# A change to a kernel

A Trainium2 kernel in raw Bass. Each change is traced through the code before it is run; then its result is given, and at the end why.

## The inputs

The reference program's inputs, by name, type and shape:

~~~text
L0_attn_hidden_states: float32 [8, 512, 128]
L0_attn_W_in: float32 [128, 256]
L0_attn_W_xproj: float32 [128, 40]
L0_attn_W_dt: float32 [8, 128]
L0_attn_b_dt: float32 [128]
L0_attn_A_log: float32 [128, 16]
L0_attn_D: float32 [128]
L0_attn_W_out: float32 [256, 128]
L0_attn_K_x: float32 [128, 1, 4]
L0_attn_b_x: float32 [128]
L0_attn_K_z: float32 [128, 1, 4]
L0_attn_b_z: float32 [128]
L0_ffn_router_w: float32 [16, 128]
L0_ffn_bias: float32 [16]
L0_ffn_gate_w: float32 [16, 128, 128]
L0_ffn_up_w: float32 [16, 128, 128]
L0_ffn_down_w: float32 [16, 128, 128]
L0_ffn_sh_gate_w: float32 [128, 256]
L0_ffn_sh_up_w: float32 [128, 256]
L0_ffn_sh_down_w: float32 [256, 128]
~~~

## The kernel

This version passes the check below. Parts that the changes do not touch are left out, as marked.

~~~python
import numpy as np
import concourse.bass as bass
from concourse import mybir
from collections import namedtuple
from contextlib import ExitStack
FP32 = mybir.dt.float32
F32R = mybir.dt.float32r
ALU = mybir.AluOpType
ACT = mybir.ActivationFunctionType
AX = mybir.AxisListType
P = 128
D = 128
BATCH, SEQ = 8, 512
TT = SEQ // P
Q = 32
E, NSH = 16, 2
NE = E + NSH
BLOCKS = BATCH * NE
GROUPS, TOP_EXPERTS, TOP_GROUPS = 4, 4, 2
EPG = E // GROUPS
ROUTE_SCALE = 2.5
NS, RANK, TAPS = 16, 8, 4
EPS = 1e-5
LAG = 4
ACTS = 3
C_SLOTS = 8
PARTS = 2
PAIRS = NS // 2
ALL_PAIRS = BATCH * PAIRS
RING = 4
SUM_LAG = 3
# ... lines 32 to 34 left out
def need(eng, sem, n):
    if n > 0:
        eng.wait_ge(sem, n)
class Steps:
    def __init__(self, eng, sem, base):
        self.eng, self.sem, self.base, self.n = eng, sem, base, 0
    def do(self, ins):
        ins.then_inc(self.sem, 1)
        self.n += 1
    def settle(self):
        need(self.eng, self.sem, self.base + self.n)
def program(nc, x_in, w_in, w_xproj, w_dt, b_dt, a_log, d_skip, w_out, k_x, b_x, k_z, b_z,
            router_w, route_bias, gate_w, up_w, down_w, sh_gate_w, sh_up_w, sh_down_w, out):
    ctx = ExitStack()
    with ctx:
        def sb(name, shape, dt=FP32):
            return ctx.enter_context(nc.sbuf_tensor(name, shape, dt))
        x_sb = sb("x_sb", [P, BATCH, TT, D])
        ident = sb("ident", [P, P])
# ... lines 54 to 63 left out
        bank = [ctx.enter_context(nc.psum_tensor(f"bank{n}", [P, 2, SEQ], FP32)) for n in range(4)]
# ... lines 65 to 67 left out
        before = sb("before", [P, GROUPS, GROUPS])
# ... lines 69 to 74 left out
        with nc.sbuf_tensor("states", [P, 2, 2, SEQ], FP32) as states:
            pass
        act_hi = sb("act_hi", [P, LAG, SEQ], F32R)
        with nc.sbuf_tensor("z_third", [P, SEQ], FP32) as z_third:
            pass
        act_lo = sb("act_lo", [P, LAG, SEQ], F32R)
        out_t = sb("out_t", [P, SEQ])
# ... lines 82 to 84 left out
        c_dram = nc.dram_tensor("c_dram", (2, BATCH, E, SEQ), FP32, kind="Internal").ap()
        c2_dram = nc.dram_tensor("c2_dram", (BATCH, NS, SEQ), FP32, kind="Internal").ap()
# ... lines 87 to 135 left out
        f1.after, f2.mamba = mamba, mamba
        with nc.Block() as block:
            @block.sync
            def _(sp):
                setup.load(sp)
                f1.load_weights_of_rows(sp)
                mamba.load_c(sp)
                f2.load_weights_of_rows(sp)
# ... lines 144 to 183 left out
            def _(dve):
# ... lines 185 to 193 left out
                for g, _ in enumerate(mamba.dve_pairs(dve)):
                    if g == 1:
                        f1.dve_last(dve, mamba.y_acc)
                    for _ in range(FRONT_DVE.get(g, 0)):
                        next(front)
                for _ in front:
                    pass
                tail = mamba.dve_tail(dve)
                for g, _ in enumerate(f2.dve_blocks(dve)):
                    if g == 1:
                        next(tail)
                f2.dve_last(dve, f2.misc)
            @block.tensor
            def _(pe):
                f1.pe_front(pe)
                head = mamba.pe_head(pe)
                for g, _ in enumerate(f1.pe_blocks(pe)):
                    if g in (37, 38):
                        setup.pe_delta_weight(pe, g - 37, f1)
# ... lines 213 to 223 left out
                        next(tail)
                        next(tail)
                    if g == 1:
                        next(tail)
                f2.pe_last(pe)
HEAD_DVE = (101, 102, 104, 126, 127, 129, 134, 135, 136, 137)
HEAD_POOL = (102, 127, 129)
HEAD_ACT = (105, 106, 109, 113, 117, 120, 124, 125, 128, 131, 132, 133, 135, 137)
HEAD_PE = (108, 111, 112, 115, 116, 119, 122, 123, 127, 130, 133, 134)
FRONT_DVE = {41: 1, 43: 1, 45: 1, 54: 2, 55: 2, 56: 2, 57: 2, 58: 2, 59: 1, 60: 1, 61: 1, 62: 1}
FRONT_POOL = (44, 58)
FRONT_ACT = (46, 48, 50, 52, 54, 56)
FRONT_PE = (49, 51, 52)
class Setup:
    CHUNKS = [(0, NSH), (NSH, 6), (6, 10), (10, 14), (14, NE)]
    SELECTS = 1 + PARTS
    def __init__(self, nc, ctx, m):
        self.nc, self.m = nc, m
        def sem(name):
            return ctx.enter_context(nc.semaphore(name))
        self.x_loaded = [sem("x_first"), sem("x_second"), sem("x_rest")]
        self.router_loaded, self.bias_loaded, self.small_loaded = (
            sem("router_loaded"), sem("bias_loaded"), sem("small_loaded"))
        self.experts_loaded = [sem(f"experts_loaded{n}") for n in range(len(self.CHUNKS))]
        self.idents, self.selects, self.consts, self.halves = (
            sem("idents"), sem("selects"), sem("consts"), sem("halves"))
        self.selector_done, self.edges = sem("selector_done"), sem("edges")
        self.hi_done, self.lo_done = sem("hi_done"), [sem(f"lo_done{n}") for n in range(len(self.CHUNKS))]
        self.taps_done, self.xp_pe, self.xp_act = sem("taps_done"), sem("xp_pe"), sem("xp_act")
        self.a_step = sem("a_step")
    def load(self, sp):
        m = self.m
        x_sb, stage, x_in = m["x_sb"], m["stage"], m["x_in"]
        def load_x(a, b, done):
            sp.dma_start(x_sb[:, a:b], x_in[a:b].rearrange("b (t p) d -> p b t d", p=P)).then_inc(done, 16)
        load_x(0, 1, self.x_loaded[0])
        sp.dma_start(m["router_sb"][:, 0:E], m["router_w"]).then_inc(self.router_loaded, 16)
        for n, ((a, b), done) in enumerate(zip(self.CHUNKS, self.experts_loaded)):
            if a == 0:
# ... lines 263 to 267 left out
            for part, src in enumerate(srcs):
                sp.dma_start(stage[:, a:b, part, :], src).then_inc(done, 16)
            if n == 0:
                load_x(1, 2, self.x_loaded[1])
# ... lines 272 to 282 left out
        for dst, src in small:
            sp.dma_start(dst, src).then_inc(self.small_loaded, 16)
        self.small = 16 * len(small)
    def wait_small(self, eng):
        eng.wait_ge(self.small_loaded, self.small)
    def wait_row(self, eng, row):
        eng.wait_ge(self.x_loaded[min(row, 2)], 16)
# ... lines 290 to 311 left out
    def low_part(self, engine, queue, n):
        a, b = self.CHUNKS[n]
        flat = lambda v: v[:, a:b].rearrange("p e n c -> p (e n c)")
        queue.wait_ge(self.hi_done, n + 1)
        engine.tensor_tensor(flat(self.m["w_lo"]), flat(self.m["stage"]),
                             flat(self.m["w_hi"]).bitcast(FP32), ALU.subtract).then_inc(self.lo_done[n], 1)
    def pool_low_parts(self, pool):
        for n in (1, 2):
            self.low_part(self.nc.gpsimd, pool, n)
    def dve_low_part(self, dve, n):
        self.low_part(self.nc.vector, dve, n)
    def pe_wait_parts(self, pe, k):
        for n, (a, _) in enumerate(self.CHUNKS):
            if k == a:
                pe.wait_ge(self.lo_done[n], 1)
    def act_high_parts(self, ae, n):
        a, b = self.CHUNKS[n]
        ae.wait_ge(self.experts_loaded[n], 48)
        self.nc.scalar.activation(self.m["w_hi"][:, a:b], self.m["stage"][:, a:b], ACT.Copy
                                  ).then_inc(self.hi_done, 1)
    def act_selector(self, ae):
        m = self.m
        ae.wait_ge(self.selects, self.SELECTS)
        self.nc.scalar.activation(m["sel_n"][:], m["sel_n_row"][:], ACT.Copy).then_inc(self.selector_done, 1)
    def pool_taps(self, pool, n):
        m = self.m
        h, k = divmod(n, TAPS)
        self.wait_small(pool)
        self.nc.gpsimd.tensor_tensor(m["w_tap"][:, h, k, :], m["w_in_sb"][:, h, :], m["taps_row"][:, h, :, k],
                                     ALU.mult).then_inc(self.taps_done, 1)
# ... lines 342 to 354 left out
    def pe_delta_weight(self, pe, step, f1):
        nc, m = self.nc, self.m
        if step == 0:
            self.wait_small(pe)
            f1.onto_misc(pe, self.xp_act, 1)
            nc.tensor.transpose(f1.misc[0:RANK, 0:P], m["w_xp"][:, 0:RANK], m["ident"][:, :]).then_inc(self.xp_pe, 1)
        else:
            f1.onto_misc(pe, self.xp_act, 2)
            nc.tensor.matmul(f1.misc[:, 0:P], m["w_xp_t"][:, :], m["w_dt_sb"][:, :], start=True,
                             stop=True).then_inc(self.xp_pe, 1)
    def act_delta_weight(self, ae, step, misc):
        nc, m = self.nc, self.m
        ae.wait_ge(self.xp_pe, step + 1)
        dst, src = (m["w_xp_t"][:, :], misc[0:RANK, 0:P]) if step == 0 else (m["w_delta"][:, :], misc[:, 0:P])
        nc.scalar.activation(dst, src, ACT.Copy).then_inc(self.xp_act, 1)
    def act_decay_rates(self, ae):
        nc, m = self.nc, self.m
        self.wait_small(ae)
        nc.scalar.activation(m["a_neg"][:, :], m["a_log_sb"][:, :], ACT.Exp).then_inc(self.a_step, 1)
        ae.wait_ge(self.a_step, 1)
        nc.scalar.mul(m["a_neg"][:, :], m["a_neg"][:, :], -1.0).then_inc(self.a_step, 1)
class Norm:
    ROW_STEPS = 2 * TT
    def __init__(self, nc, ctx, m):
        self.nc, self.m = nc, m
        def sem(name):
            return ctx.enter_context(nc.semaphore(f"norm_{name}"))
        self.step, self.mv_ready, self.var_ready, self.rstd_ready = (
            sem("step"), sem("mv_ready"), sem("var_ready"), sem("rstd_ready"))
        self.shift_ready, self.xn_ready, self.xt_ready = sem("shift_ready"), sem("xn_ready"), sem("xt_ready")
    def dve_stats(self, dve, r):
        nc, m = self.nc, self.m
        q, steps = r % 2, Steps(dve, self.step, r * TT)
        for t in range(TT):
            steps.do(nc.vector.bn_stats(m["stats"][:, q, t, :], m["x_sb"][:, r % BATCH, t, :]))
    def dve_aggregate(self, dve, r):
        nc, m = self.nc, self.m
        dve.wait_ge(self.step, (r + 1) * TT)
        for t in range(TT):
            last = nc.vector.bn_aggr(m["mean_var"][:, r % 2, t, :], m["stats"][:, r % 2, t, :])
        last.then_inc(self.mv_ready, 1)
    def pool_root(self, pool, r, rows):
        nc, m = self.nc, self.m
        q = slice(r % 2, r % 2 + rows)
        pool.wait_ge(self.mv_ready, r + rows)
        need(pool, self.xn_ready, r - 2 + rows)
        nc.gpsimd.tensor_scalar(m["var_eps"][:, q, :], m["mean_var"][:, q, :, 1], EPS, None, ALU.add
                                ).then_inc(self.var_ready, rows)
        pool.wait_ge(self.var_ready, r + rows)
        nc.gpsimd.tensor_tensor(m["rstd"][:, q, :], m["var_eps"][:, q, :], m["minus_half"][:, q, :], ALU.pow
                                ).then_inc(self.rstd_ready, rows)
    def dve_shift(self, dve, r, rows):
        nc, m = self.nc, self.m
        q = slice(r % 2, r % 2 + rows)
        dve.wait_ge(self.rstd_ready, r + rows)
        nc.vector.scalar_tensor_tensor(m["shift"][:, q, :], m["mean_var"][:, q, :, 0], -1.0, m["rstd"][:, q, :],
                                       ALU.mult, ALU.mult).then_inc(self.shift_ready, rows)
    def act_apply(self, ae, r):
        nc, m = self.nc, self.m
        q = r % 2
        ae.wait_ge(self.shift_ready, r + 1)
        need(ae, self.xt_ready, r - 1)
        for t in range(TT):
            last = nc.scalar.activation(m["xn"][:, q, t, :], m["x_sb"][:, r % BATCH, t, :], ACT.Identity,
                                        scale=m["rstd"][:, q, t:t + 1], bias=m["shift"][:, q, t:t + 1])
        last.then_inc(self.xn_ready, 1)
    def pe_transpose(self, pe, r, dst):
        nc, m = self.nc, self.m
        pe.wait_ge(self.xn_ready, r + 1)
        for t in range(TT):
            last = nc.tensor.transpose(dst[:, t * P:(t + 1) * P], m["xn"][:, r % 2, t, :], m["ident"][:, :])
        last.then_inc(self.xt_ready, 1)
Prep = namedtuple("Prep", "apply turn copy logits scores route")
SLOW = Prep((6, 7), (8, 10), (9, 11), 13, 14, {15 + n: 1 for n in range(14)})
QUICK = Prep((5, 6), (7, 9), (8, 10), 12, 13, {14 + n: 2 for n in range(7)})
class Ffn:
    FIRST_STEPS, ROUTE_STEPS = 27, 25
    STORED = 16 * P // Q
    PAIRED = {2: 9, 4: 37, 6: 73}, {2: 1, 4: 37, 6: 73}
    def __init__(self, nc, ctx, m, p, setup, norm, c_dram, out):
        self.nc, self.m, self.p, self.setup, self.norm = nc, m, p, setup, norm
        self.c_dram, self.out, self.first = c_dram, out, p * 2 * BATCH
        bank = m["bank"]
        self.h_bank, self.u_bank, self.s_bank = bank[0], bank[1], bank[2]
        self.acc, self.misc = bank[3][:, 0, :], bank[3][:, 1, :]
        self.misc_reader = None
        self.mamba = self.after = None
        def sem(name):
            return ctx.enter_context(nc.semaphore(f"f{p + 1}_{name}"))
        self.h_ready, self.u_ready, self.sg_ready, self.w_done = (
            sem("h_ready"), sem("u_ready"), sem("sg_ready"), sem("w_done"))
        self.act_ready, self.hi_ready, self.lo_ready, self.down_done = (
            sem("act_ready"), sem("hi_ready"), sem("lo_ready"), sem("down_done"))
        self.acc_read, self.ot_ready, self.x_added = sem("acc_read"), sem("ot_ready"), sem("x_added")
        self.xt_copied, self.logits_ready, self.tanh_ready, self.score_ready = (
            sem("xt_copied"), sem("logits_ready"), sem("tanh_ready"), sem("score_ready"))
        self.x_hi_ready, self.x_lo_ready, self.turned = sem("x_hi_ready"), sem("x_lo_ready"), sem("turned")
        self.comb_ready, self.ct_turned, self.ct_stored = sem("comb_ready"), sem("ct_turned"), sem("ct_stored")
        self.c_loaded = [sem(f"c_loaded{n}") for n in range(C_SLOTS)]
        self.route_step = sem("route_step")
        self.stored = sem("stored") if out is not None else None
        self.spread_ready = sem("spread_ready") if out is None else None
        self.scratch = self.s_bank[:, 1, :] if out is None else self.acc
    def route_score(self, r, rows):
        nt = rows * TT
        if r == 0:
            return self.scratch[:, 0:nt * Q].rearrange("p (t e) -> p t e", t=nt)
        return self.m["score"][:, TT * (r % 2):TT * (r % 2) + nt]
    def step_of(self, g):
        for r, at in reversed(self.PAIRED[self.p].items()):
            if at <= g < at + 2 * NE:
                return r, g - at
        return None, None
    def steps_of(self, r):
        return QUICK if self.p == 0 and r == 2 else SLOW
    def rows_before(self, r):
        if self.p:
            return r // 2
        return r if r < 2 else 1 + r // 2
    def load_weights_of_rows(self, sp):
        m = self.m
        rows = None if self.out is None else self.out.rearrange("b (t p) d -> b p t d", p=P)
        c_parts = self.c_dram.rearrange("b e (t k) -> b t e k", k=P)
        def store_row(r):
            sp.wait_ge(self.ct_turned, r + 1)
            for t in range(TT):
                sp.dma_start(c_parts[r, t], m["c_rows"][t * Q:t * Q + E, r % 2]).then_inc(self.ct_stored, 16)
        store_row(0)
        for r in range(BATCH):
            sp.wait_ge(self.ct_stored, self.STORED * (r + 1))
            for e in range(2 if self.p == 0 and r == 0 else 0, E):
                if self.mamba and r == 0 and e < C_SLOTS:
                    sp.wait_ge(self.mamba.mul_done, ALL_PAIRS - RING + e // 2 + 1)
                need(sp, self.w_done, r * E + e - C_SLOTS + 1)
                sp.dma_start(m["c_ring"][:, e % C_SLOTS, :], self.c_dram[r, e].partition_broadcast(P)
                             ).then_inc(self.c_loaded[e % C_SLOTS], 16)
                if e == 4 and r % 2 == 0 and r >= 2:
                    store_row(r + 1)
                if rows is not None and r and e == E - 4:
                    sp.wait_ge(self.x_added, r)
                    sp.dma_start(rows[r - 1], m["x_sb"][:, r - 1]).then_inc(self.stored, 16)
            if r == 0 or r % 2 and r + 1 < BATCH:
                store_row(r + 1)
        if rows is not None:
            sp.wait_ge(self.x_added, BATCH)
            sp.dma_start(rows[BATCH - 1], m["x_sb"][:, BATCH - 1]).then_inc(self.stored, 16)
            sp.wait_ge(self.stored, 16 * BATCH)
    def pool_low_x(self, pool, r):
        m, q = self.m, r % 2
        pool.wait_ge(self.x_hi_ready, r + 1)
        self.nc.gpsimd.tensor_tensor(m["x_lo"][:, q], m["xt"][:, q], m["x_hi"][:, q].bitcast(FP32),
                                     ALU.subtract).then_inc(self.x_lo_ready, 1)
    def pool_front(self, pool):
        self.norm.pool_root(pool, self.first, 1)
        self.norm.pool_root(pool, self.first + 1, 1)
        self.pool_low_x(pool, 0)
    def pool_front_pieces(self, pool):
        self.norm.pool_root(pool, self.first, 2)
        yield
        self.pool_low_x(pool, 0)
        yield
# ... lines 516 to 532 left out
    def act_copy_xt(self, ae, r):
        nc, m = self.nc, self.m
        ae.wait_ge(self.norm.xt_ready, self.first + r + 1)
        need(ae, self.x_lo_ready, r - 1)
        nc.scalar.activation(m["xt"][:, r % 2], self.misc, ACT.Copy).then_inc(self.xt_copied, 1)
    def act_high_x(self, ae, r):
        nc, m = self.nc, self.m
        ae.wait_ge(self.xt_copied, r + 1)
        nc.scalar.activation(m["x_hi"][:, r % 2], m["xt"][:, r % 2], ACT.Copy).then_inc(self.x_hi_ready, 1)
    def act_scores(self, ae, r, rows):
        nc, m = self.nc, self.m
        b, cols = self.rows_before(r), slice(P * (r % 2), P * (r % 2 + rows))
        flat = lambda v: v[:].rearrange("p r k -> p (r k)")[:, cols]
        ae.wait_ge(self.logits_ready, b + 1)
        nc.scalar.activation(flat(m["th"]), self.misc[:, 0:rows * P], ACT.Tanh, scale=0.5).then_inc(self.tanh_ready, 1)
        ae.wait_ge(self.tanh_ready, b + 1)
        if r > 1:
            ae.wait_ge(self.turned, b)
        nc.scalar.activation(flat(m["score_rows"]), flat(m["th"]), ACT.Copy, scale=0.5, bias=0.5
                             ).then_inc(self.score_ready, 1)
    def act_read_acc(self, ae, i):
        ae.wait_ge(self.down_done, (i + 1) * NE)
        need(ae, self.ot_ready, i)
        self.nc.scalar.activation(self.m["out_t"][:, :], self.acc, ACT.Copy, scale=0.5).then_inc(self.acc_read, 1)
    def act_front(self, ae):
        norm, setup = self.norm, self.setup
        self.nc.scalar.preload_act_table_set("silu_and_others")
        norm.act_apply(ae, self.first)
        self.act_copy_xt(ae, 0)
        self.act_high_x(ae, 0)
        setup.act_high_parts(ae, 0)
        self.act_scores(ae, 0, 1)
        norm.act_apply(ae, self.first + 1)
        setup.act_high_parts(ae, 1)
    def act_front_pieces(self, ae):
        norm = self.norm
        norm.act_apply(ae, self.first)
        yield
        norm.act_apply(ae, self.first + 1)
        yield
        self.act_copy_xt(ae, 0)
        yield
        self.act_copy_xt(ae, 1)
        yield
        self.act_scores(ae, 0, 2)
        yield
        self.act_high_x(ae, 0)
        yield
    def act_blocks(self, ae):
        nc, m, norm = self.nc, self.m, self.norm
        if self.p:
            nc.scalar.preload_act_table_set("silu_and_others")
        for i in range(BATCH):
            for k in range(NE):
# ... lines 587 to 592 left out
                else:
                    if self.mamba and g == NSH:
                        ae.wait_ge(self.mamba.y_ready, BATCH)
                    if self.mamba and g == NSH + 1:
                        ae.wait_ge(self.mamba.x_added, BATCH)
                    need(ae, self.w_done, i * E + k - NSH - 1)
                    if self.p == 0 and g == 5:
# ... lines 600 to 604 left out
                    need(ae, self.down_done, j - LAG + 1)
                    if self.mamba and j in (0, 2):
                        ae.wait_ge(self.mamba.sum_done, ALL_PAIRS - RING + 1 + j // 2)
                    nc.scalar.activation(m["act_hi"][:, j % LAG], m["act"][:, j % ACTS], ACT.Copy
                                         ).then_inc(self.hi_ready, 1)
                if i and k == LAG - 1:
                    self.act_read_acc(ae, i - 1)
                if self.p == 0 and g == 1:
                    self.act_copy_xt(ae, 1)
                if self.p == 0 and g == 5:
                    self.act_scores(ae, 1, 1)
                r, step = self.step_of(g)
                at = self.steps_of(r)
                if step in at.apply:
                    norm.act_apply(ae, self.first + r + at.apply.index(step))
                if step in at.copy:
                    self.act_copy_xt(ae, r + at.copy.index(step))
                if step == at.scores:
                    self.act_scores(ae, r, 2)
                if k == 6 and i + 1 < BATCH:
                    self.act_high_x(ae, i + 1)
                yield
    def act_last(self, ae):
        self.act_read_acc(ae, BATCH - 1)
    def dve_route(self, dve, r, rows):
        nc, m = self.nc, self.m
        b, nt = self.rows_before(r), rows * TT
        tiles = slice(TT * (r % 2), TT * (r % 2) + nt)
        s = Steps(dve, self.route_step, self.FIRST_STEPS + (b - 1) * self.ROUTE_STEPS if b else 0)
        (biased, pair_sum, g_score, g_ge, g_gt, masked, top8, above, tied, n_above, tie_at, picked, total) = (
            m[n][:, 0:nt * m[n].shape[1] // (2 * TT)] for n in (
                "biased pair_sum g_score g_ge g_gt masked top8 above tied n_above tie_at picked total").split())
        g_rank, g_in = m["g_rank"][:, 0:nt * GROUPS], m["g_in"][:, 0:nt * GROUPS]
# ... lines 638 to 654 left out
        cols = slice(P * (r % 2), P * (r % 2 + rows))
# ... lines 656 to 681 left out
        s.do(nc.vector.tensor_tensor(g_ge, g_ge, m["before"][:].unsqueeze(1).broadcast_to([P, nt, GROUPS, GROUPS]),
                                     ALU.mult))
# ... lines 684 to 743 left out
    def dve_front(self, dve):
        norm, setup = self.norm, self.setup
        for r in range(2):
            setup.wait_row(dve, r)
            norm.dve_stats(dve, r)
            norm.dve_aggregate(dve, r)
            norm.dve_shift(dve, r, 1)
        setup.dve_low_part(dve, 0)
        dve.wait_ge(setup.bias_loaded, 16)
        dve.wait_ge(setup.idents, 4)
        for _ in self.dve_route(dve, 0, 1):
            pass
    def dve_front_pieces(self, dve):
        norm = self.norm
        for r in range(2):
            norm.dve_stats(dve, self.first + r)
            norm.dve_aggregate(dve, self.first + r)
            yield
        norm.dve_shift(dve, self.first, 2)
        yield
        yield from self.dve_route(dve, 0, 2)
    def dve_add(self, dve, i, src):
        m = self.m
        dve.wait_ge(self.ot_ready, i + 1)
        self.nc.vector.tensor_tensor(m["x_sb"][:, i], m["x_sb"][:, i], src.rearrange("p (t d) -> p t d", t=TT),
                                     ALU.add).then_inc(self.x_added, 1)
    def dve_last(self, dve, src):
        self.dve_add(dve, BATCH - 1, src)
    def dve_blocks(self, dve):
        nc, m, norm = self.nc, self.m, self.norm
        routing = self.dve_route(dve, 1, 1) if self.p == 0 else None
        for i in range(BATCH):
            for k in range(NE):
                g, e = i * NE + k, k - NSH
                dve.wait_ge(self.sg_ready, g + 1)
                if k >= NSH:
                    w = i * E + e
                    silu, weight = self.s_bank[:, g % 2], m["c_ring"][:, e % C_SLOTS, :]
                    if self.p == 0 and w < 2:
                        silu, weight = m["sg"][:, g % 2], (self.misc, self.acc)[w]
                        dve.wait_ge(self.spread_ready, w + 1)
                    else:
                        skipped = 1 if self.p == 0 and e % C_SLOTS < 2 else 0
                        dve.wait_ge(self.c_loaded[e % C_SLOTS], 16 * (w // C_SLOTS + 1 - skipped))
                    need(dve, self.act_ready, g - 1)
                    nc.vector.tensor_tensor(m["sg"][:, g % 2], silu, weight,
                                            ALU.mult).then_inc(self.w_done, 1)
                dve.wait_ge(self.u_ready, g + 1)
                if k >= NSH:
                    dve.wait_ge(self.w_done, w + 1)
                need(dve, self.lo_ready, g - ACTS + 1)
                nc.vector.tensor_tensor(m["act"][:, g % ACTS], m["sg"][:, g % 2], self.u_bank[:, g % 2],
                                        ALU.mult).then_inc(self.act_ready, 1)
                r, step = self.step_of(g)
                if i and k == 6:
                    self.dve_add(dve, i - 1, self.misc)
                if self.p == 0 and 6 <= g < 14:
                    next(routing, None)
                    if g < 11:
                        next(routing, None)
                if g == 9 and self.p == 0:
                    self.setup.wait_row(dve, 2)
                if step in (0, 1):
                    norm.dve_stats(dve, self.first + r + step)
                if step in (1, 2):
                    norm.dve_aggregate(dve, self.first + r + step - 1)
                if step == 4:
                    norm.dve_shift(dve, self.first + r, 2)
                if step is not None:
                    route = self.steps_of(r).route
                    if step == min(route):
                        routing = self.dve_route(dve, r, 2)
                    for _ in range(route.get(step, 0)):
                        next(routing, None)
                yield
    def onto_misc(self, pe, sem, n):
        if self.misc_reader:
            pe.wait_ge(*self.misc_reader)
        self.misc_reader = sem, n
    def pe_transpose_xn(self, pe, r):
        self.onto_misc(pe, self.xt_copied, r + 1)
        self.norm.pe_transpose(pe, self.first + r, self.misc)
    def pe_logits(self, pe, r, rows):
        nc, m = self.nc, self.m
        self.onto_misc(pe, self.tanh_ready, self.rows_before(r) + 1)
        pe.wait_ge(self.xt_copied, r + rows)
        for n in range(rows * TT):
            q, t = n // TT, n % TT
            last = nc.tensor.matmul(self.misc[t * Q:(t + 1) * Q, q * P:(q + 1) * P], m["router_sb"][:, :],
                                    m["xt"][:, (r + q) % 2, t * P:(t + 1) * P], start=True, stop=True)
        last.then_inc(self.logits_ready, 1)
    def pe_spread_first(self, pe):
        self.onto_misc(pe, self.w_done, 1)
        pe.wait_ge(self.ct_turned, 1)
        for e, dst in enumerate((self.misc, self.acc)):
            for t in range(TT):
                last = self.nc.tensor.matmul(dst[:, t * P:(t + 1) * P],
                                             self.m["ident"][:, t * Q + e:t * Q + e + 1].broadcast_to([P, P]),
                                             self.m["c_rows"][:, 0], start=True, stop=True)
            last.then_inc(self.spread_ready, 1)
    def pe_down(self, pe, j):
        nc, m = self.nc, self.m
        i, k = divmod(j, NE)
        pe.wait_ge(self.lo_ready, j + 1)
        if k == 0:
            need(pe, self.acc_read, i)
            if self.p == 0 and i == 0:
                pe.wait_ge(self.w_done, 2)
            if self.mamba and i == 0:
                pe.wait_ge(self.mamba.rows_copied, 2 * BATCH)
        hi, lo = m["w_hi"][:, k, 2, :], m["w_lo"][:, k, 2, :]
        first, last = k == 0, k == NE - 1
        nc.tensor.matmul(self.acc, hi, m["act_hi"][:, j % LAG], start=first, stop=False, skip_group_check=True)
        nc.tensor.matmul(self.acc, lo, m["act_hi"][:, j % LAG], start=False, stop=False, skip_group_check=True)
        nc.tensor.matmul(self.acc, hi, m["act_lo"][:, j % LAG], start=False, stop=last,
                         skip_group_check=True).then_inc(self.down_done, 1)
    def pe_transpose_out(self, pe, i, dst):
        nc, m = self.nc, self.m
        pe.wait_ge(self.acc_read, i + 1)
        for t in range(TT):
            last = nc.tensor.transpose(dst[:, t * P:(t + 1) * P], m["out_t"][:, t * P:(t + 1) * P], m["ident"][:, :])
        last.then_inc(self.ot_ready, 1)
    def pe_product(self, pe, dst, n, g):
        nc, m = self.nc, self.m
        i, k = divmod(g, NE)
        x_hi, x_lo = m["x_hi"][:, i % 2], m["x_lo"][:, i % 2]
        if k == 0:
            pe.wait_ge(self.x_hi_ready, i + 1)
        nc.tensor.matmul(dst, m["w_hi"][:, k, n, :], x_hi, start=True, stop=False)
        nc.tensor.matmul(dst, m["w_lo"][:, k, n, :], x_hi, start=False, stop=False)
        if k == 0:
            pe.wait_ge(self.x_lo_ready, i + 1)
        return nc.tensor.matmul(dst, m["w_hi"][:, k, n, :], x_lo, start=False, stop=True)
    def pe_front(self, pe):
        pe.wait_ge(self.setup.idents, 4)
        self.pe_transpose_xn(pe, 0)
        pe.wait_ge(self.setup.router_loaded, 16)
        self.pe_logits(pe, 0, 1)
    def pe_front_pieces(self, pe):
        mamba = self.mamba
        pe.wait_ge(mamba.soft_act, mamba.SQUARES + (BATCH - 2) * mamba.ACT_SOFT + 2)
        self.pe_transpose_xn(pe, 0)
        yield
        self.pe_transpose_xn(pe, 1)
        yield
        self.pe_logits(pe, 0, 2)
        yield
    def pe_blocks(self, pe):
        for i in range(BATCH):
            for k in range(NE):
                g = i * NE + k
                if self.p == 0 and i == 0:
                    self.setup.pe_wait_parts(pe, k)
                if self.mamba and g == 0:
                    pe.wait_ge(self.mamba.scan_done, ALL_PAIRS - 1)
                need(pe, self.sg_ready, g - 1)
                self.pe_product(pe, self.h_bank[:, g % 2], 0, g).then_inc(self.h_ready, 1)
                if i and k < LAG:
                    self.pe_down(pe, g - LAG)
                if self.mamba and g == 0:
                    pe.wait_ge(self.mamba.scan_done, ALL_PAIRS)
                need(pe, self.act_ready, g - 1)
                self.pe_product(pe, self.u_bank[:, g % 2], 1, g).then_inc(self.u_ready, 1)
                if k >= LAG:
                    self.pe_down(pe, g - LAG)
                if self.p == 0 and g == 1:
                    self.pe_transpose_xn(pe, 1)
                if self.p == 0 and g == 2:
                    self.pe_spread_first(pe)
                if self.p == 0 and g == 4:
                    self.pe_logits(pe, 1, 1)
                if i and k == 5:
                    self.onto_misc(pe, self.x_added, i)
                    self.pe_transpose_out(pe, i - 1, self.misc)
                r, step = self.step_of(g)
                at = self.steps_of(r)
                if step in at.turn:
                    self.pe_transpose_xn(pe, r + at.turn.index(step))
                if step == at.logits:
                    self.pe_logits(pe, r, 2)
                yield
    def pe_last(self, pe):
        for j in range(BLOCKS - LAG, BLOCKS):
            self.pe_down(pe, j)
        self.onto_misc(pe, self.x_added, BATCH)
        self.pe_transpose_out(pe, BATCH - 1, self.misc)
class Mamba:
    ACT_SOFT, POOL_SOFT = 11, 5
    SQUARES = 7
    SOFT_PIECES = (0, 0, 0, 2, 2, 2, 0, 0)
    def __init__(self, nc, ctx, m, setup, norm, c_dram, f1):
        self.nc, self.m, self.setup, self.norm, self.c_dram, self.f1 = nc, m, setup, norm, c_dram, f1
        bank = m["bank"]
        self.b_bank = bank[0], bank[1]
        self.y_acc, self.misc = bank[2][:, 0, :], bank[2][:, 1, :]
        self.front = bank[3]
        room = m["stage"][:].rearrange("p a b c -> p (a b c)")
        size = 2 * SEQ
        self.decay = room[:, 0:RING * size].rearrange("p (a s l) -> p a s l", a=RING, s=2)
        self.staged = room[:, RING * size:(RING + 2) * size].rearrange("p (a s l) -> p a s l", a=2, s=2)
        assert (RING + 2) * size + SEQ <= NE * 3 * P
        sg, act = m["sg"], m["act"]
        last = room[:, (RING + 2) * size:(RING + 2) * size + SEQ]
        self.soft_bufs = sg[:, 0], sg[:, 1], act[:, 0], (sg[:, 0], act[:, 1], m["out_t"][:, :], last)
        s, d = self.staged, self.decay
        self.first_bufs = s[:, 0, 0], s[:, 0, 1], s[:, 1, 0], (s[:, 0, 0], s[:, 1, 1], d[:, 3, 0], d[:, 3, 1])
        self.bc_rows = m["bc_rows"]
        self.z_rows = m["z"][:, 0], m["z"][:, 1], m["z_third"][:, :]
        def sem(name):
            return ctx.enter_context(nc.semaphore(f"mb_{name}"))
        self.xt_copied, self.conv_x, self.conv_z = sem("xt_copied"), sem("conv_x"), sem("conv_z")
        self.u_gated, self.z_gated, self.raw_copied = sem("u_gated"), sem("z_gated"), sem("raw_copied")
        self.bc_ready, self.dt_ready = sem("bc_ready"), sem("dt_ready")
        self.rows_copied, self.parts_ready, self.c_stored = sem("rows_copied"), sem("parts_ready"), sem("c_stored")
        self.c_loaded = [sem(f"c_loaded{n}") for n in range(RING)]
        self.soft_act, self.soft_mul, self.du_ready = sem("soft_act"), sem("soft_mul"), sem("du_ready")
        self.b_ready, self.decay_ready, self.zeroed = sem("b_ready"), sem("decay_ready"), sem("zeroed")
        self.in_done, self.scan_done, self.mul_done, self.sum_done = (
            sem("in_done"), sem("scan_done"), sem("mul_done"), sem("sum_done"))
        self.y_ready, self.out_ready, self.x_added = sem("y_ready"), sem("out_ready"), sem("x_added")
    def state(self, g):
        n = g % RING
        if n >= 2:
            return self.staged[:, n - 2]
        return self.m["states"][:, n]
    def load_c(self, sp):
        m = self.m
        for i in range(BATCH):
# ... lines 972 to 983 left out
    def pool_low_rows(self, pool, r):
        pool.wait_ge(self.rows_copied, 2 * (r + 1))
        low = self.m["bc_parts"][0:2 * NS, r % 2, :]
        self.nc.gpsimd.tensor_tensor(low, self.bc_rows[0:2 * NS, :], low.bitcast(FP32),
                                     ALU.subtract).then_inc(self.parts_ready, 1)
# ... lines 989 to 1004 left out
    def pool_head(self, pool):
        self.norm.pool_root(pool, BATCH, 2)
        yield
        self.norm.pool_root(pool, BATCH + 2, 2)
        yield
        self.pool_low_rows(pool, 0)
        yield
# ... lines 1012 to 1029 left out
    def act_copy_xt(self, ae, r, src):
        ae.wait_ge(self.norm.xt_ready, BATCH + r + 1)
        need(ae, self.conv_z, r)
        self.nc.scalar.activation(self.m["x_pad"][:, 1:SEQ + 1], src, ACT.Copy).then_inc(self.xt_copied, 1)
    def act_raw(self, ae, r, h, src):
        ae.wait_ge(self.conv_z if h else self.conv_x, r + 1)
        dst = self.z_rows[r] if h else self.m["u"][:, r]
        self.nc.scalar.activation(dst, src, ACT.Copy).then_inc(self.raw_copied, 1)
    def act_gelu_first_u(self, ae):
        m = self.m
        ae.wait_ge(self.raw_copied, 3)
        self.nc.scalar.activation(m["u"][:, 0:2], m["u"][:, 0:2], ACT.Gelu, bias=m["b_x_sb"][:, 0:1]).then_inc(self.u_gated, 2)
        self.nc.scalar.preload_act_table_set("silu_and_others")
# ... lines 1043 to 1055 left out
    def act_parts(self, ae, r, src):
        nc, m = self.nc, self.m
        ae.wait_ge(self.bc_ready, r + 1)
        need(ae, self.parts_ready, r)
        need(ae, self.c_stored, 16 * r)
        nc.scalar.activation(m["bc_parts"][0:4 * NS, r % 2, :], src[0:4 * NS, :], ACT.Copy
                             ).then_inc(self.rows_copied, 1)
        nc.scalar.activation(self.bc_rows[0:4 * NS, :], src[0:4 * NS, :], ACT.Copy).then_inc(self.rows_copied, 1)
    def act_soft(self, ae, r, src, then=None):
# ... lines 1065 to 1069 left out
        s.do(nc.scalar.activation(absolute, src, ACT.Abs, bias=m["b_dt_sb"][:, 0:1]))
        s.do(nc.scalar.activation(relu, src, ACT.Relu, bias=m["b_dt_sb"][:, 0:1]))
# ... lines 1072 to 1074 left out
        s.do(nc.scalar.activation(e, absolute, ACT.Exp, scale=-1.0))
# ... lines 1076 to 1092 left out
    def act_decays(self, ae, g):
        nc, m = self.nc, self.m
        i, n = divmod(g, PAIRS)
        need(ae, self.scan_done, g - RING + 1)
        if n == 0:
            ae.wait_ge(self.soft_mul, (i + 1) * self.POOL_SOFT)
        if g < RING:
            ae.wait_ge(self.zeroed, 1 if g < RING - 1 else 2)
        for s in range(2):
            nc.scalar.activation(self.decay[:, g % RING, s, 1:SEQ], m["delta"][:, i % 2, 1:SEQ], ACT.Exp,
                                 scale=m["a_neg"][:, 2 * n + s:2 * n + s + 1]).then_inc(self.decay_ready, 1)
    def act_head(self, ae):
        misc = self.f1.misc
# ... lines 1106 to 1194 left out
    def dve_input(self, dve, g):
        nc, m = self.nc, self.m
        i, n = divmod(g, PAIRS)
        if n == 0:
            dve.wait_ge(self.du_ready, i + 1)
        dve.wait_ge(self.b_ready, g + 1)
        b = self.b_bank[g % 2][:]
        nc.vector.tensor_tensor(b, m["du"][:, i % 2].unsqueeze(1).broadcast_to([P, 2, SEQ]), b,
                                ALU.mult).then_inc(self.in_done, 1)
    def dve_skip_term(self, dve, i):
        m = self.m
        dve.wait_ge(self.sum_done, (i + 1) * PAIRS)
        need(dve, self.out_ready, i)
        self.nc.vector.scalar_tensor_tensor(m["y_sb"][:, :], m["u"][:, i % 3], m["d_sb"][:, 0:1], self.y_acc, ALU.mult,
                                            ALU.add).then_inc(self.y_ready, 1)
    def dve_add(self, dve, i):
        m = self.m
        dve.wait_ge(self.out_ready, i + 1)
        self.nc.vector.tensor_tensor(m["x_sb"][:, i], m["x_sb"][:, i], self.misc.rearrange("p (t d) -> p t d", t=TT),
                                     ALU.add).then_inc(self.x_added, 1)
    def dve_pairs(self, dve):
        nc, norm = self.nc, self.norm
# ... lines 1217 to 1219 left out
        for i in range(BATCH):
            for n in range(PAIRS):
# ... lines 1222 to 1225 left out
                if g < 2:
                    dve.wait_ge(self.f1.down_done, BLOCKS - 2 + 2 * g)
                nc.vector.tensor_tensor_scan(flat(self.state(g)), flat(self.decay[:, g % RING]),
                                             flat(self.b_bank[g % 2][:]), 0.0, ALU.mult, ALU.add
# ... lines 1230 to 1236 left out
                    if n == 3:
                        norm.dve_shift(dve, BATCH + i + 3, 2)
                if i and n == 2:
                    self.dve_skip_term(dve, i - 1)
                if i and n == 5:
                    self.dve_add(dve, i - 1)
                yield
    def dve_tail(self, dve):
        self.dve_skip_term(dve, BATCH - 1)
        self.dve_add(dve, BATCH - 1)
        yield
    def pe_conv(self, pe, r, h, taps, dst):
        nc, m = self.nc, self.m
        pe.wait_ge(self.xt_copied, r + 1)
        for k in taps:
            last = nc.tensor.matmul(dst, m["w_tap"][:, h, k, :], m["x_pad"][:, k:k + SEQ],
                                    start=(k == 0), stop=(k == TAPS - 1))
        if TAPS - 1 in taps:
            last.then_inc(self.conv_z if h else self.conv_x, 1)
    def pe_bc(self, pe, r, dst):
        m = self.m
        pe.wait_ge(self.u_gated, r + 1)
        self.nc.tensor.matmul(dst[0:4 * NS, :], m["w_bc"][:].rearrange("p a b -> p (a b)"), m["u"][:, r % 3],
                              start=True, stop=True).then_inc(self.bc_ready, 1)
    def pe_delta(self, pe, r, dst):
        m = self.m
        self.nc.tensor.matmul(dst, m["w_delta"][:, :], m["u"][:, r % 3], start=True,
                              stop=True).then_inc(self.dt_ready, 1)
    def pe_spread(self, pe, g):
        m = self.m
        i, n = divmod(g, PAIRS)
        need(pe, self.scan_done, g - 1)
        if n == 0:
            pe.wait_ge(self.parts_ready, i + 1)
        for s in range(2):
            last = self.nc.tensor.matmul(self.b_bank[g % 2][:, s, :], m["sel_n"][:, 2 * n + s:2 * n + s + 1].broadcast_to([P, P]),
                                         m["bc_parts"][:, i % 2, :], start=True, stop=True)
        last.then_inc(self.b_ready, 1)
    def pe_add_states(self, pe, g):
        i, n = divmod(g, PAIRS)
        if g == 0:
            pe.wait_ge(self.f1.x_added, BATCH)
        if n == 0:
            need(pe, self.y_ready, i)
        pe.wait_ge(self.mul_done, g + 1)
        for s in range(2):
            last = self.nc.tensor.matmul(self.y_acc, self.m["ident"][:, :], self.state(g).rearrange(
                "p s l -> p s l")[:, s, :], start=(n == 0 and s == 0), stop=(n == PAIRS - 1 and s == 1), skip_group_check=True)
        last.then_inc(self.sum_done, 1)
    def pe_project_out(self, pe, i, tiles):
        nc, m = self.nc, self.m
        pe.wait_ge(self.y_ready, i + 1)
        pe.wait_ge(self.z_gated, i + 1)
        for t in tiles:
            cols = slice(t * P, (t + 1) * P)
            nc.tensor.matmul(self.misc[:, cols], m["y_sb"][:, cols], m["w_out_sb"][:, 0, :], start=True, stop=False)
            last = nc.tensor.matmul(self.misc[:, cols], self.z_rows[i % 3][:, cols], m["w_out_sb"][:, 1, :], start=False,
                                    stop=True)
        if TT - 1 in tiles:
            last.then_inc(self.out_ready, 1)
    def pe_first_conv(self, pe, r, h):
        self.f1.onto_misc(pe, self.raw_copied, 2 * r + h + 1)
        self.pe_conv(pe, r, h, [0, 1], self.f1.misc)
        yield
        self.pe_conv(pe, r, h, [2, 3], self.f1.misc)
        yield
    def pe_head(self, pe):
        f1, misc = self.f1, self.f1.misc
# ... lines 1305 to 1371 left out
    def pe_tail(self, pe):
        for g in range(ALL_PAIRS - SUM_LAG, ALL_PAIRS):
            self.pe_add_states(pe, g)
            yield
        pe.wait_ge(self.x_added, BATCH - 1)
        self.pe_project_out(pe, BATCH - 1, range(TT))
        yield
_INS = ["L0_attn_hidden_states", "L0_attn_W_in", "L0_attn_W_xproj", "L0_attn_W_dt", "L0_attn_b_dt",
# ... lines 1380 to 1382 left out
_COLUMNS = {"L0_attn_b_dt", "L0_attn_D", "L0_attn_b_x", "L0_attn_b_z"}
def kernel(**inputs):
# ... lines 1385 to 1388 left out
    for name in _INS:
# ... lines 1390 to 1398 left out
        args.append(nc.dram_tensor(f"in_{name}", a.shape, mybir.dt.from_np(a.dtype), kind="ExternalInput").ap())
    args.append(nc.dram_tensor("out_0", (BATCH, SEQ, D), FP32, kind="ExternalOutput").ap())
# ... lines 1401 to 1404 left out
~~~

## The check

Each version is built for the chip and then run in the instruction-level simulator with its race detector on. The run must end, and the outputs must be finite and agree with the reference within bounds. A version can fail by a data race, a semaphore race, a deadlock, NaN or inf, wrong values, a read of memory that it has not written, or a refusal by the build. The simulator fills memory that was never written with NaN and refuses most reads of bytes that still belong to an earlier tile.

## Change 1, to the kernel above

~~~diff
--- before.py
+++ after.py
@@ -200,7 +200,7 @@
                     pass
                 tail = mamba.dve_tail(dve)
                 for g, _ in enumerate(f2.dve_blocks(dve)):
-                    if g == 1:
+                    if g < 2:
                         next(tail)
                 f2.dve_last(dve, f2.misc)
             @block.tensor
@@ -230,7 +230,7 @@
 HEAD_POOL = (102, 127, 129)
 HEAD_ACT = (105, 106, 109, 113, 117, 120, 124, 125, 128, 131, 132, 133, 135, 137)
 HEAD_PE = (108, 111, 112, 115, 116, 119, 122, 123, 127, 130, 133, 134)
-FRONT_DVE = {41: 1, 43: 1, 45: 1, 54: 2, 55: 2, 56: 2, 57: 2, 58: 2, 59: 1, 60: 1, 61: 1, 62: 1}
+FRONT_DVE = {41: 1, 43: 1, 45: 1, 54: 2, 55: 2, 56: 2, 57: 2, 58: 1, 59: 1, 60: 1, 61: 1, 62: 1}
 FRONT_POOL = (44, 58)
 FRONT_ACT = (46, 48, 50, 52, 54, 56)
 FRONT_PE = (49, 51, 52)
@@ -430,13 +430,15 @@
 class Ffn:
     FIRST_STEPS, ROUTE_STEPS = 27, 25
     STORED = 16 * P // Q
-    PAIRED = {2: 9, 4: 37, 6: 73}, {2: 1, 4: 37, 6: 73}
+    HALVES = slice(0, SEQ // 2), slice(SEQ // 2, SEQ)
+    PAIRED = {2: 9, 4: 37, 6: 73}, {2: 6, 4: 37, 6: 73}
     def __init__(self, nc, ctx, m, p, setup, norm, c_dram, out):
         self.nc, self.m, self.p, self.setup, self.norm = nc, m, p, setup, norm
         self.c_dram, self.out, self.first = c_dram, out, p * 2 * BATCH
         bank = m["bank"]
         self.h_bank, self.u_bank, self.s_bank = bank[0], bank[1], bank[2]
         self.acc, self.misc = bank[3][:, 0, :], bank[3][:, 1, :]
+        self.last_banks = self.misc, self.h_bank[:, 0, :]
         self.misc_reader = None
         self.mamba = self.after = None
         def sem(name):
@@ -468,8 +470,6 @@
     def steps_of(self, r):
         return QUICK if self.p == 0 and r == 2 else SLOW
     def rows_before(self, r):
-        if self.p:
-            return r // 2
         return r if r < 2 else 1 + r // 2
     def load_weights_of_rows(self, sp):
         m = self.m
@@ -496,9 +496,11 @@
             if r == 0 or r % 2 and r + 1 < BATCH:
                 store_row(r + 1)
         if rows is not None:
-            sp.wait_ge(self.x_added, BATCH)
-            sp.dma_start(rows[BATCH - 1], m["x_sb"][:, BATCH - 1]).then_inc(self.stored, 16)
-            sp.wait_ge(self.stored, 16 * BATCH)
+            for n in range(2):
+                tiles = slice(n * TT // 2, (n + 1) * TT // 2)
+                sp.wait_ge(self.x_added, BATCH + n)
+                sp.dma_start(rows[BATCH - 1][:, tiles], m["x_sb"][:, BATCH - 1, tiles]).then_inc(self.stored, 16)
+            sp.wait_ge(self.stored, 16 * (BATCH + 1))
     def pool_low_x(self, pool, r):
         m, q = self.m, r % 2
         pool.wait_ge(self.x_hi_ready, r + 1)
@@ -574,7 +576,7 @@
         yield
         self.act_copy_xt(ae, 1)
         yield
-        self.act_scores(ae, 0, 2)
+        self.act_scores(ae, 0, 1)
         yield
         self.act_high_x(ae, 0)
         yield
@@ -611,7 +613,7 @@
                     self.act_read_acc(ae, i - 1)
                 if self.p == 0 and g == 1:
                     self.act_copy_xt(ae, 1)
-                if self.p == 0 and g == 5:
+                if g == (3 if self.p else 5):
                     self.act_scores(ae, 1, 1)
                 r, step = self.step_of(g)
                 at = self.steps_of(r)
@@ -625,7 +627,14 @@
                     self.act_high_x(ae, i + 1)
                 yield
     def act_last(self, ae):
-        self.act_read_acc(ae, BATCH - 1)
+        if self.out is None:
+            self.act_read_acc(ae, BATCH - 1)
+            return
+        ae.wait_ge(self.down_done, BLOCKS)
+        ae.wait_ge(self.ot_ready, BATCH - 1)
+        for cols in self.HALVES:
+            self.nc.scalar.activation(self.m["out_t"][:, cols], self.acc[:, cols], ACT.Copy, scale=0.5
+                                      ).then_inc(self.acc_read, 1)
     def dve_route(self, dve, r, rows):
         nc, m = self.nc, self.m
         b, nt = self.rows_before(r), rows * TT
@@ -761,17 +770,23 @@
             yield
         norm.dve_shift(dve, self.first, 2)
         yield
-        yield from self.dve_route(dve, 0, 2)
+        yield from self.dve_route(dve, 0, 1)
     def dve_add(self, dve, i, src):
         m = self.m
         dve.wait_ge(self.ot_ready, i + 1)
         self.nc.vector.tensor_tensor(m["x_sb"][:, i], m["x_sb"][:, i], src.rearrange("p (t d) -> p t d", t=TT),
                                      ALU.add).then_inc(self.x_added, 1)
     def dve_last(self, dve, src):
-        self.dve_add(dve, BATCH - 1, src)
+        if self.out is None:
+            self.dve_add(dve, BATCH - 1, src)
+            return
+        for n, cols in enumerate(self.HALVES):
+            x = self.m["x_sb"][:, BATCH - 1].rearrange("p t d -> p (t d)")[:, cols]
+            dve.wait_ge(self.ot_ready, BATCH + n)
+            self.nc.vector.tensor_tensor(x, x, self.last_banks[n][:, 0:SEQ // 2], ALU.add).then_inc(self.x_added, 1)
     def dve_blocks(self, dve):
         nc, m, norm = self.nc, self.m, self.norm
-        routing = self.dve_route(dve, 1, 1) if self.p == 0 else None
+        routing = self.dve_route(dve, 1, 1)
         for i in range(BATCH):
             for k in range(NE):
                 g, e = i * NE + k, k - NSH
@@ -797,6 +812,10 @@
                 r, step = self.step_of(g)
                 if i and k == 6:
                     self.dve_add(dve, i - 1, self.misc)
+                if self.p and 4 <= g < 14:
+                    next(routing, None)
+                    if g < 8:
+                        next(routing, None)
                 if self.p == 0 and 6 <= g < 14:
                     next(routing, None)
                     if g < 11:
@@ -857,6 +876,13 @@
         nc.tensor.matmul(self.acc, lo, m["act_hi"][:, j % LAG], start=False, stop=False, skip_group_check=True)
         nc.tensor.matmul(self.acc, hi, m["act_lo"][:, j % LAG], start=False, stop=last,
                          skip_group_check=True).then_inc(self.down_done, 1)
+    def pe_transpose_last(self, pe):
+        nc, m = self.nc, self.m
+        for n, (dst, cols) in enumerate(zip(self.last_banks, self.HALVES)):
+            pe.wait_ge(self.acc_read, BATCH + n)
+            for t in range(TT // 2):
+                last = nc.tensor.transpose(dst[:, t * P:(t + 1) * P], m["out_t"][:, cols][:, t * P:(t + 1) * P], m["ident"][:, :])
+            last.then_inc(self.ot_ready, 1)
     def pe_transpose_out(self, pe, i, dst):
         nc, m = self.nc, self.m
         pe.wait_ge(self.acc_read, i + 1)
@@ -886,7 +912,7 @@
         yield
         self.pe_transpose_xn(pe, 1)
         yield
-        self.pe_logits(pe, 0, 2)
+        self.pe_logits(pe, 0, 1)
         yield
     def pe_blocks(self, pe):
         for i in range(BATCH):
@@ -910,7 +936,7 @@
                     self.pe_transpose_xn(pe, 1)
                 if self.p == 0 and g == 2:
                     self.pe_spread_first(pe)
-                if self.p == 0 and g == 4:
+                if g == (2 if self.p else 4):
                     self.pe_logits(pe, 1, 1)
                 if i and k == 5:
                     self.onto_misc(pe, self.x_added, i)
@@ -926,7 +952,7 @@
         for j in range(BLOCKS - LAG, BLOCKS):
             self.pe_down(pe, j)
         self.onto_misc(pe, self.x_added, BATCH)
-        self.pe_transpose_out(pe, BATCH - 1, self.misc)
+        self.pe_transpose_last(pe)
 class Mamba:
     ACT_SOFT, POOL_SOFT = 11, 5
     SQUARES = 7
@@ -1243,6 +1269,7 @@
                 yield
     def dve_tail(self, dve):
         self.dve_skip_term(dve, BATCH - 1)
+        yield
         self.dve_add(dve, BATCH - 1)
         yield
     def pe_conv(self, pe, r, h, taps, dst):
~~~

### Trace

1. Hunks in order.
- DVE tail: `next(tail)` now at g = 0 and 1; `dve_tail` gains a yield between skip term and add.
- `FRONT_DVE[58]` 2 to 1.
- `HALVES`; `PAIRED` for p = 1 starts pair 2 at g = 6 instead of 1.
- `last_banks` = `misc` (bank[3][:,1]) and `h_bank[:,0]` (bank[0]).
- `rows_before` loses its p = 1 branch: 0, 1, 2, 3, 4 for r = 0, 1, 2, 4, 6.
- Final store in two halves, waits `x_added` 8 and 9, `stored` 144.
- f2 front: `act_scores`, `dve_route` and `pe_logits` for row 0 only; row 1 moves into the blocks (PE g = 2, ACT g = 3, DVE g = 4..13).
- `act_last` and `dve_last` split into halves only when `out` is set.
- `pe_transpose_last` is new; `pe_last` calls it.

2. Who calls `pe_last`. `act_last` and `dve_last` branch on `self.out is None`; `pe_last` has no such branch and always calls `pe_transpose_last`. The only printed call is `f2.pe_last(pe)`. Lines 213 to 223 of the tensor block and `pe_between`/`pe_pairs` are left out, so how f1's last row is transposed is not printed. The printed lines bear on it: `f1.dve_last(dve, mamba.y_acc)` adds from `y_acc` (bank[2]), while `pe_last` in the passing code writes `self.misc` (bank[3]). `pe_last` therefore cannot be the producer for f1's last add; `pe_transpose_out` takes a `dst` and stays in place. f1's path is unaltered.

3. f2's last row, counts. `acc_read` is 7 after rows 0..6; the two halves bring it to 8 and 9, and `pe_transpose_last` waits 8 and 9. `ot_ready` is 7, then 8, 9; `dve_last` waits 8, 9. `x_added` is 7, then 8, 9; SP waits 8, 9. `stored`: 7 stores plus 2 gives 144 = 16·9. All waits can be met.

4. Last row, banks. ACT reads `acc` (bank[3][:,0]) twice after `down_done` 144, PE writes `misc`, a different 2 KiB bank. `out_t` rewrite: `ae.wait_ge(self.ot_ready, 7)` covers row 6's transposes. First half into `misc`: `onto_misc` waits on the earlier reader; the last set was at i = 7, k = 5, `(x_added, 7)`, as pair 6 ends its misc use by g = 87. Row 6's add is thus done. Second half into `h_bank[:,0]`: who read it last? Block g = 142, by ACT's silu and possibly DVE. PE's `pe_down(143)` waits `lo_ready` 144, which follows `act_ready` 144 and `sg_ready` 144, so those reads are complete. DVE reads `misc` while PE writes bank[0]: no collision. Half n holds tiles 2n, 2n+1, matching columns 256n.. of flattened `x_sb` and the store's `tiles`.

5. Tail split. `dve_tail` now yields twice and `next(tail)` runs twice: no exhaustion. The skip term moves to after block 0; it waits `sum_done` 64, and PE runs two `next(tail)` before the `g == 1` case, in a partly hidden loop. In the passing code the PE tail has four pieces: three `pe_add_states`, one projection. If PE's third add came only after its block 1, does DVE block PE? PE block 1 waits `sg_ready` ≥ 0 and `act_ready` ≥ 0, nothing from DVE block 1, so `sum_done` 64 arrives regardless. `act_hi` j = 2 waits `sum_done` 62 only. No cycle.

6. Front pieces. `FRONT_DVE` sum falls by one; leftover pieces are drained by `for _ in front: pass`. Could the sum exceed the pieces? Old sum 3+10+4 = 17, new 16. Pieces are 3 plus the yields of `dve_route`, whose body is mostly left out. The `SLOW` route gives 14 steps for a route with b > 0; f1's row 1 gets 8+5 = 13 calls; the new f2 row 1 gets 10+4 = 14. A b = 0 route with 14 yields gives 17, with 13 gives 16. Both admit 16 calls.

7. `route_step` base. With rows = 1, b = 0 for row 0 uses `FIRST_STEPS` = 27, then 27 + 25(b−1). In the passing code f2 ran (0, rows 2) with 27 steps and f1 ran (0, 1) with 27, and f1 ran (1, 1) and pairs with 25, so the step count follows b, not rows. f2's new sequence (0,1), (1,1), (2,2), (4,2), (6,2) has the same bases as f1's.

8. Row 1 logits at g = 2 into `misc` (bank[3][:,1]). `onto_misc` waits the earlier reader `(tanh_ready, 1)`, and sets `(tanh_ready, 2)`. `xt[:,1]` was copied in the front, `xt_copied` 2 is waited. Does the mamba tail use bank[3]? `pe_project_out` writes mamba's `misc`, bank[2][:,1]. `act_scores(1,1)` at g = 3: b = 1, waits `logits_ready` 2, writes columns 128..256 of `th` and `score_rows`, disjoint from row 0's columns, and skips `turned` for r = 1. Were these columns still read by f1's last route? That finished before mamba ran. For r = 2, `turned` ≥ 2 covers rows 0 and 1, provided one increment per route, which is in hidden lines.

9. Overlap of routing with pair 2. Row 1 routes on g = 4..13; pair 2 starts at g = 6, route begins at step 15, g = 21, so `routing` is replaced only after 14 calls. Pair 2: stats g = 6, 7 overwrite `stats`/`mean_var` slots 0, 1, last read in the front. `act_apply` at g = 12, 13 waits `xt_ready`. `act_copy_xt(2)` at g = 15 writes `xt[:,0]` after `x_lo_ready` 1; `act_copy_xt(3)` at g = 17 writes `xt[:,1]` and waits `x_lo_ready` 2, from `pool_low_x(1)`, which follows `act_high_x(1)` at g = 6. The row 1 logits' read of `xt[:,1]` is ordered by ACT's wait on `logits_ready` 2 at g = 3. Turns at g = 14, 16, logits g = 19, scores g = 20; at g = 23 `onto_misc` waits `tanh_ready` 3, met at g = 20. Route ends at g = 34, before row 2's first weight use at g = 38.

10. SP. `store_row(1)` after row 0's loads waits `ct_turned` 2, now reached by g = 13. Row 0's load e = 15 needs `w_done` 8 (g = 9), so nothing DVE needs before g = 13 sits behind it. `store_row(2)` waits `ct_turned` 3; row 2's loads are needed at g = 38, after g = 34. `rows_before` changes counts in the hidden part of `dve_route`; those lines are left out. `route_score` for r = 0 uses `acc` as scratch, 4·32 columns, in the front; row 1 uses `score[:, 4:8]` in SBUF, written by its own route. Pair 2's stats read `x_sb` rows 2, 3, added earlier on DVE, with waits in between on later DVE results.

11. Weighing. Counts in the split ending agree, banks are disjoint, and no wait cycle appears in printed lines. Open points lie in hidden code: f1's last transposes, the pool schedule under the shifted `PAIRED`, and the route's yield count. The riskiest new access is PE's write to `h_bank[:,0]`, closed by `pe.wait_ge(self.lo_ready, j + 1)` in `pe_down(143)`. The forecast is a pass.

Verdict before the run: it passes the check (chance of passing: 70 in 100).

### Result

The version passed the check. It also gave the right result on a Trainium2 chip.

## Why change 1 passed

A near version failed with a data race:

~~~text
PsumBankConflict: PSUM bank conflict (core 0): DVE READ(bank3) and the earlier PE WRITE(bank3) both use PSUM bank 7, partitions 0-31, and nothing orders them: the earlier instruction is PE instruction #3226 and engine DVE is only synchronized with PE instructions through #3224.
Prior Instruction I-12397 :  PE Matmult out=[dt.float32@bank3_set+896:[[1024, 128], [1, 128]]] in=[dt.float32@ident_set:[[128, 128], [1, 128]], dt.float32@out_t_set+384:[[512, 128], [1, 128]]] start_tensor_calc=True stop_tensor_calc=True is_transpose=True tile_size=(128, 128) tile_position=(0, 0)  update:S[f2_ot_ready]++1
[cut]
~~~

From that version to this one:

~~~diff
--- before.py
+++ after.py
@@ -439,4 +439,5 @@
         self.h_bank, self.u_bank, self.s_bank = bank[0], bank[1], bank[2]
         self.acc, self.misc = bank[3][:, 0, :], bank[3][:, 1, :]
+        self.last_banks = self.misc, self.h_bank[:, 0, :]
         self.misc_reader = None
         self.mamba = self.after = None
@@ -783,5 +784,5 @@
             x = self.m["x_sb"][:, BATCH - 1].rearrange("p t d -> p (t d)")[:, cols]
             dve.wait_ge(self.ot_ready, BATCH + n)
-            self.nc.vector.tensor_tensor(x, x, src[:, cols], ALU.add).then_inc(self.x_added, 1)
+            self.nc.vector.tensor_tensor(x, x, self.last_banks[n][:, 0:SEQ // 2], ALU.add).then_inc(self.x_added, 1)
     def dve_blocks(self, dve):
         nc, m, norm = self.nc, self.m, self.norm
@@ -876,10 +877,10 @@
         nc.tensor.matmul(self.acc, hi, m["act_lo"][:, j % LAG], start=False, stop=last,
                          skip_group_check=True).then_inc(self.down_done, 1)
-    def pe_transpose_last(self, pe, dst):
-        nc, m = self.nc, self.m
-        for n in range(len(self.HALVES)):
+    def pe_transpose_last(self, pe):
+        nc, m = self.nc, self.m
+        for n, (dst, cols) in enumerate(zip(self.last_banks, self.HALVES)):
             pe.wait_ge(self.acc_read, BATCH + n)
-            for t in range(n * TT // 2, (n + 1) * TT // 2):
-                last = nc.tensor.transpose(dst[:, t * P:(t + 1) * P], m["out_t"][:, t * P:(t + 1) * P], m["ident"][:, :])
+            for t in range(TT // 2):
+                last = nc.tensor.transpose(dst[:, t * P:(t + 1) * P], m["out_t"][:, cols][:, t * P:(t + 1) * P], m["ident"][:, :])
             last.then_inc(self.ot_ready, 1)
     def pe_transpose_out(self, pe, i, dst):
@@ -952,5 +953,5 @@
             self.pe_down(pe, j)
         self.onto_misc(pe, self.x_added, BATCH)
-        self.pe_transpose_last(pe, self.misc)
+        self.pe_transpose_last(pe)
 class Mamba:
     ACT_SOFT, POOL_SOFT = 11, 5
~~~

The most fragile place is f2's split ending. The halves overlap on purpose: DVE adds half 0 after `ot_ready` 8 while PE, released by `acc_read` 9, transposes half 1. In the near version `pe_transpose_last(pe, self.misc)` put both halves into `misc`, which is `bank[3][:, 1, :]`, one 2 KiB bank, and `dve_last` read `src[:, cols]`. The message shows this: DVE reads bank 7 synchronized only through PE #3224, while #3226 is the transpose of `out_t_set+384` into `bank3_set+896` (512 + 384, tile 3), which increments `f2_ot_ready`. The DVE instruction is cut from the message, but it can only be the first-half add: the second add waits `ot_ready` 9, which #3226 itself supplies. The columns are disjoint, but the Trainium skill's page "PSUM — Partial Sum Buffer" states that two engines on one bank and quadrant collide even at different addresses; message and page agree.

The line that keeps this version right is `self.last_banks = self.misc, self.h_bank[:, 0, :]`. Half 1 goes to `bank[0]`, so DVE's read of `misc` and PE's second pair of transposes touch different banks, and `dve.wait_ge(self.ot_ready, BATCH + n)` orders each add after its own half. The overwrite of `h_bank[:, 0]` follows `pe_down(143)`, which waits `lo_ready` 144. The kernel before the change had no overlap: one `ot_ready` increment followed all four transposes, and `dve_add` waited for it.

The trace in hindsight. Step 4 decided it: "DVE reads `misc` while PE writes bank[0]: no collision", with the counts of step 3. Step 4's chain from `lo_ready` 144 back to the readers of `h_bank` runs through left-out lines of `act_blocks` and `pool_blocks`. Step 2 inferred f1's last transposes, step 5 the PE tail loop, and steps 6 to 8 the yields, step counts and `turned` increments of `dve_route`, and step 11 left the pool schedule open; all rested on left-out lines. The run settles these doubts: it ended with no race, deadlock or wrong value. Step 11 ranked the overwrite of `h_bank[:,0]` as riskiest, while the near version failed on the overlap in `misc`.

To carry over. When a PE-to-DVE handoff through PSUM is split into halves so that the two engines overlap, check that the half PE is still writing lies in a different bank from the half DVE is reading; disjoint columns of one bank and quadrant are not enough.
